# A change to a kernel

A Trainium2 kernel in raw Bass. Each change is traced through the code before it is run; then its result is given, and at the end why.

## The inputs

From the reference program:

~~~python
kernel_name = 'mk_seq_postln_d1_jaxref_r4_b59cee'
_drawn_inputs = setup_inputs
def setup_inputs(seed: int=0):
    np.random.seed(seed)
    _w = jnp.asarray
    def _L0_attn_setup():
        import jax, jax.numpy as jnp
        import numpy as np
        IN_FEATURES = 512
        HEAD_NUM = 64
        D = IN_FEATURES // HEAD_NUM
        SCALE = float(np.sqrt(D))
        key = jax.random.key(seed)
        ks = jax.random.split(key, 9)
        F = IN_FEATURES
        x = jax.random.normal(ks[0], (4, 256, F), dtype=jnp.float32)
        w = lambda k: jax.random.normal(k, (F, F), dtype=jnp.float32) * 0.02
        b = lambda k: jax.random.normal(k, (F,), dtype=jnp.float32) * 0.01
        return {'x': x, 'Wq': w(ks[1]), 'bq': b(ks[2]), 'Wk': w(ks[3]), 'bk': b(ks[4]), 'Wv': w(ks[5]), 'bv': b(ks[6]), 'Wo': w(ks[7]), 'bo': b(ks[8])}
    _L0_attn_in = _L0_attn_setup()
    def _L0_ffn_setup():
        import jax, jax.numpy as jnp
        import numpy as np
        TOPK = 6
        CAP = 256
        ROUTE_SCALE = 1.0
        key = jax.random.key(seed)
        k = jax.random.split(key, 6)
        B, T, C = (2, 512, 512)
        E, H, HS = (64, 64, 128)
        std = 0.01
        return {'x': jax.random.normal(k[0], (B, T, C), jnp.float32), 'w_gate': jax.random.normal(k[1], (C, E), jnp.float32) * std, 'w_shared_up': jax.random.normal(k[2], (C, 2 * HS), jnp.float32) * std, 'w_shared_down': jax.random.normal(k[3], (HS, C), jnp.float32) * std, 'w_up': jax.random.normal(k[4], (E, C, 2 * H), jnp.float32) * std, 'w_down': jax.random.normal(k[5], (E, H, C), jnp.float32) * std}
    _L0_ffn_in = _L0_ffn_setup()
    _d = {'L0_attn_x': _L0_attn_in['x'], 'L0_attn_Wq': _L0_attn_in['Wq'], 'L0_attn_bq': _L0_attn_in['bq'], 'L0_attn_Wk': _L0_attn_in['Wk'], 'L0_attn_bk': _L0_attn_in['bk'], 'L0_attn_Wv': _L0_attn_in['Wv'], 'L0_attn_bv': _L0_attn_in['bv'], 'L0_attn_Wo': _L0_attn_in['Wo'], 'L0_attn_bo': _L0_attn_in['bo'], 'L0_ffn_w_gate': _L0_ffn_in['w_gate'], 'L0_ffn_w_shared_up': _L0_ffn_in['w_shared_up'], 'L0_ffn_w_shared_down': _L0_ffn_in['w_shared_down'], 'L0_ffn_w_up': _L0_ffn_in['w_up'], 'L0_ffn_w_down': _L0_ffn_in['w_down']}
    _x0 = _d['L0_attn_x']
    _d['L0_attn_x'] = jax.random.normal(jax.random.fold_in(jax.random.key(seed), 1), (1, 2048, 512), dtype=_x0.dtype)
    del _x0
    return _d
def setup_inputs(seed=0):
    import zlib
    import numpy as np
    out = dict(_drawn_inputs(seed))
    spreads = {}
    factors = {'L0_attn_Wq': 8.0,
     'L0_attn_bq': 8.0,
     'L0_attn_Wk': 8.0,
     'L0_attn_bk': 8.0,
     'L0_attn_Wv': 7.693,
     'L0_attn_bv': 8.0,
     'L0_attn_Wo': 6.288,
     'L0_attn_bo': 5.907,
     'L0_ffn_w_gate': 8.0,
     'L0_ffn_w_shared_up': 8.0,
     'L0_ffn_w_shared_down': 8.0,
     'L0_ffn_w_up': 8.0,
     'L0_ffn_w_down': 8.0}
    for name, (base, spread) in spreads.items():
        noise = np.random.default_rng([zlib.crc32(name.encode()), seed]).standard_normal(out[name].shape)
        drawn = base * np.exp(spread * noise) if base else spread * noise
        out[name] = jnp.asarray(drawn.astype(out[name].dtype))
    for name, factor in factors.items():
        out[name] = (out[name] * factor).astype(out[name].dtype)
    return out
~~~

## The kernel

This version passes the check below. Parts that the changes do not touch are left out, as marked.

~~~python
from contextlib import ExitStack
import numpy as np
import concourse.bass as bass
from concourse import mybir
F32 = mybir.dt.float32
F32R = mybir.dt.float32r
BF16 = mybir.dt.bfloat16
U32 = mybir.dt.uint32
ALU = mybir.AluOpType
ACT = mybir.ActivationFunctionType
AX = mybir.AxisListType
P = 128
BANK = 512
class Counter:
    def __init__(self, handle):
        self.handle, self.count = handle, 0
    def add(self, n):
        self.count += n
        return (self, self.count)
class Queue:
    def __init__(self):
        self.ops, self.seen = [], {}
    def wait(self, *marks):
        for mark in marks:
            if mark is None:
                continue
            counter, value = mark
            if self.seen.get(id(counter), 0) < value:
                self.seen[id(counter)] = value
                self.ops.append(lambda e, h=counter.handle, v=value: e.wait_ge(h, v))
    def do(self, op, counter=None, by=1):
        if counter is None:
            self.ops.append(op)
            return None
        self.ops.append(lambda e, h=counter.handle: op(e).then_inc(h, by))
        return counter.add(by)
    def run(self, e):
        for op in self.ops:
            op(e)
def build(nc, x, Wq, bq, Wk, bk, Wv, bv, Wo, bo, w_gate, w_sup, w_sdown, w_up, w_down, out):
    _, T, C = x.shape
    D = 64
    H = C // D
    SCALE = float(np.sqrt(8.0))
    E = w_gate.shape[1]
    HE = w_down.shape[1]
    HS = w_sdown.shape[0]
    TOPK, CAP, EPS = 6, 256, 1e-5
    KC = C // P
    NT = T // P
    QC = 256
    QT = QC // P
    NCH = T // QC
    HALF = T // 2
    KT4 = T // P // 4
    SKIP = 1 << 17
    ctx = ExitStack()
    with ctx:
        def sb(name, shape, dt=F32, stack=ctx):
            return stack.enter_context(nc.sbuf_tensor(name, shape, dt))
        def counter(name):
            return Counter(ctx.enter_context(nc.semaphore(name)))
        def hbm(name, shape, dt=F32):
            return nc.dram_tensor(name, shape, dt).ap()
        q_hbm = hbm("q_hbm", (H // 2, 2, P, T))
        x1_hbm = hbm("x1_hbm", (T, C))
        disp_hbm = hbm("disp_hbm", (E * CAP, C))
        y_hbm = hbm("y_hbm", (E * CAP, C))
        slots = [ctx.enter_context(nc.psum_tensor(f"slot{i}", [P, 2 * BANK], F32)) for i in range(3)]
        pv_acc = ctx.enter_context(nc.psum_tensor("pv_acc", [P, BANK], F32))
        misc = ctx.enter_context(nc.psum_tensor("misc", [P, BANK], F32))
        slot_free = [[], [], []]
        slot_turn = [0]
        def take_slot():
            i = slot_turn[0] % 3
            slot_turn[0] += 1
            return i, slots[i]
        ident = sb("ident", [P, P])
        slot_of = sb("slot_of", [P, NT, TOPK], U32)
        weight_of = sb("weight_of", [P, NT, TOPK])
        half_neg = sb("half_neg", [P, 1])
        att = ExitStack()
        rows_first = ExitStack()
        stage = [sb(f"stage{i}", [P, 2, C], F32, rows_first) for i in range(NT // 2)]
        rows_first.close()
        k_stack = sb("k_stack", [P, H, T], F32R, att)
        early = ExitStack()
        raw_k = ExitStack()
# ... lines 89 to 92 left out
        w_raw += [sb(f"w_raw{i}", [P, KC, C], F32, early) for i in (1, 2)]
        q_hi.append(sb("q_hi1", [P, 2 * BANK], F32R, early))
        q_lo.append(sb("q_lo1", [P, 2 * BANK], F32R, early))
        x_lo = sb("x_lo", [P, NT, KC, P], F32R, early)
        early.close()
        v_pair = sb("v_pair", [P, NT, H, P], F32R, att)
        wo_sb = sb("wo_sb", [P, KC, C], F32, att)
        wg_sb = sb("wg_sb", [P, KC, E], F32, att)
        bo_all = sb("bo_all", [P, C], F32, att)
        before = sb("before", [P, P], BF16, att)
        ones_bf = sb("ones_bf", [P, P], BF16, att)
        iota_e = sb("iota_e", [P, E], F32, att)
        count_so_far = sb("count_so_far", [P, E], BF16, att)
        pro = ExitStack()
        x_hi = sb("x_hi", [P, NT, KC, P], F32R, pro)
        w_hi, w_lo = [None] * 2, [None] * 2
        w_hi[0], w_lo[0] = (sb(name, [P, KC, C], F32R, pro) for name in ("w_hi0", "w_lo0"))
        v_rows = ExitStack()
        bv_all = sb("bv_all", [P, C], F32, v_rows)
        v_gap = sb("v_gap", [P, C], F32, v_rows)
        v_plain = [sb(f"v_plain{i}", [P, 2, C], F32, v_rows) for i in range(2)]
        v_rows.close()
        w_hi[1], w_lo[1] = (sb(name, [P, KC, C], F32R, pro) for name in ("w_hi1", "w_lo1"))
        zeros = sb("zeros", [P, C // 2], F32, pro)
        bias_k = sb("bias_k", [P, KC], F32, pro)
        bias_q = sb("bias_q", [P, KC], F32, pro)
        pro.close()
        prob = sb("prob", [P, 2, QT, T], F32, att)
        p_hi = [sb(f"p_hi{i}", [P, 4, QC], F32R, att) for i in range(2)]
        p_lo = [sb(f"p_lo{i}", [P, 4, QC], F32R, att) for i in range(2)]
        q_stack = [sb(f"q_stack{i}", [P, 2, QC], F32R, att) for i in range(2)]
        row_min = sb("row_min", [P, 2, QT, 2], F32, att)
        row_sum = sb("row_sum", [P, 2, QT, 2], F32, att)
        row_inv = sb("row_inv", [P, QT], F32, att)
        scaled = sb("scaled", [P, QC], F32, att)
        moved = sb("moved", [P, QC], F32, att)
        feats = sb("feats", [P, H // 2, QC], F32, att)
        resid = [sb(f"resid{i}", [P, C], F32, att) for i in range(QT)]
        x1 = sb("x1", [P, C], F32, att)
        x1_t = sb("x1_t", [P, KC, P], F32, att)
        small = sb("small", [P, 20], F32, att)
        stats, top_sum, top_f = small[:, 0:6], small[:, 6:7], small[:, 7:13]
        mean_var, rstd = (small[:, 13:15], small[:, 15:17]), (small[:, 17:18], small[:, 18:19])
        score = sb("score", [P, E], F32, att)
        top = sb("top", [P, 8], F32, att)
        top_i = sb("top_i", [P, 8], U32, att)
        onehot = x1_t[:, 0:TOPK * E // P, :].rearrange("p a b -> p (a b)").rearrange("p (k e) -> p k e", e=E)
        picked = sb("picked", [P, E], BF16, att)
        place, over, slot_f = (x1_t[:, KC - 1, 8 * i:8 * i + TOPK] for i in range(3))
        scat = sb("scat", [P, TOPK], U32, att)
        att.close()
        NB, NY = 5, 3
        rows = [sb(f"rows{i}", [P, 2, C]) for i in range(NB)]
        up_w = [sb(f"up_w{i}", [P, KC, 2 * HE]) for i in range(NB)]
        down_w = [sb(f"down_w{i}", [HE, C]) for i in range(NB)]
        sup_w = sb("sup_w", [P, KC, 2 * HS])
        sdown_w = sb("sdown_w", [HS, C])
        rows_t = [sb(f"rows_t{i}", [P, KC, CAP]) for i in range(2)]
        gate_e = [sb(f"gate_e{i}", [P, CAP]) for i in range(2)]
        gate_g = [sb(f"gate_g{i}", [P, CAP]) for i in range(2)]
        hid = [sb(f"hid{i}", [P, CAP]) for i in range(2)]
        y_out = [sb(f"y_out{i}", [P, 2, C]) for i in range(NY)]
        base = sb("base", [P, NT, C])
        NG, NF = 24, 4
        got = [sb(f"got{i}", [P, C]) for i in range(NG)]
        f_stats = sb("f_stats", [P, 2, 6])
        f_mv = sb("f_mv", [P, NT, 2])
        f_rstd = sb("f_rstd", [P, NT])
        final = [sb(f"final{i}", [P, C]) for i in range(NF)]
        pe, act, dve, pool, sp = Queue(), Queue(), Queue(), Queue(), Queue()
        c_pe = {n: counter(f"pe_{n}") for n in ("fill", "scores", "turned", "pv", "misc")}
        c_act = {n: counter(f"act_{n}") for n in ("hi", "exp", "misc")}
        c_dve = {n: counter(f"dve_{n}") for n in ("min", "lo", "chain")}
        c_pool = {n: counter(f"pool_{n}") for n in ("const", "chain", "lo")}
        d = {n: counter(f"dma_{n}") for n in (
            "wk", "wq", "wv", "bias", "bv", "once", "zero", "qst0", "qst1", "moved", "feats", "resid0", "resid1", "sup", "x0", "x1", "x2", "x3", "x4", "x5", "x6", "x7",
            "q0", "q1", "st", "r0", "r1", "r2", "r3", "r4", "y0", "y1", "y2", "o0", "o1", "o2", "o3")}
        d_got = [counter(f"dma_got{i}") for i in range(NG)]
        def chain(op):
            dve.wait((c_dve["chain"], c_dve["chain"].count))
            return dve.do(op, c_dve["chain"])
        def pool_chain(op):
            pool.wait((c_pool["chain"], c_pool["chain"].count))
            return pool.do(op, c_pool["chain"])
        def bank_product(dst, pairs, start=True, stop=True):
            for n, (a, b) in enumerate(pairs[:-1]):
                pe.do(lambda e, a=a, b=b, n=n: e.matmul(dst, a, b, start=start and n == 0, stop=False))
            a, b = pairs[-1]
            return lambda e: e.matmul(dst, a, b, start=start and len(pairs) == 1, stop=stop)
# ... lines 182 to 196 left out
        def w_view(w):
            return w.rearrange("(k p) n -> p k n", p=P)
        x_rows = x.rearrange("b (g t p) n -> (b g) p t n", t=2, p=P)
        def load_x(groups):
            return [sp.do(lambda e, g=g: e.dma_start(stage[g][:, :, :], x_rows[g]), d[f"x{g}"], 16) for g in groups]
# ... lines 202 to 207 left out
        wv_in = sp.do(lambda e: e.dma_start(w_raw[2][:, :, :], w_view(Wv)), d["wv"], 16)
        def split_weights(i, landed, *free):
            act.wait(landed, *free)
            rounded = act.do(lambda e: e.activation(w_hi[i % 2][:, :, :], w_raw[i][:, :, :], ACT.Copy), c_act["hi"])
            dve.wait(rounded)
            return dve.do(lambda e: e.tensor_tensor(
                w_lo[i % 2][:, :, :], w_raw[i][:, :, :], w_hi[i % 2][:, :, :].bitcast(F32), ALU.subtract), c_dve["lo"])
        w_split = []
        for g in range(NT // 2):
# ... lines 217 to 231 left out
            x_split = dve.do(lambda e, view=view, tiles=tiles: e.tensor_tensor(
                x_lo[:, tiles, :, :], view, x_hi[:, tiles, :, :].bitcast(F32), ALU.subtract), c_dve["lo"])
            slot_free[i] = [x_split]
            if g == 4:
                w_split.append(split_weights(0, wk_in))
        sp.wait(zeros_ready)
        zero_row = zeros[:, :].unsqueeze(1).to_broadcast([P, 4, C // 2])
        disp_pieces = disp_hbm.rearrange("(g p t) (u n) -> g p (t u) n", p=P, t=2, u=2)
        zero_pieces = [lambda e, g=g: e.dma_start(disp_pieces[g], zero_row) for g in range(E * CAP // (P * 2))]
        def zero_some(count):
            for _ in range(count):
                if zero_pieces:
                    sp.do(zero_pieces.pop(0), d["zero"], 16)
        q_stored = [None] * 2
        def three_products(a, b):
            return [(a[0], b[0]), (a[0], b[1]), (a[1], b[0])]
        for n_w, (name, bias) in enumerate((("k", bias_k), ("q", bias_q))):
            for pair in range(H // 2):
                for g in range(T // (2 * BANK)):
# ... lines 251 to 260 left out
                    if name == "k":
                        zero_some(4)
                        for odd in range(2):
# ... lines 264 to 268 left out
                            slot_free[i] = [dve.do(lambda e, h=h, hi=hi, lo=lo, slot=slot, tok=tok, bias=bias, pair=pair:
                                                  e.scalar_tensor_tensor(
                                out=k_stack[lo, h, tok], in0=slot[hi, :], scalar=bias[hi, pair:pair + 1],
                                in1=k_stack[hi, h, tok].bitcast(F32), op0=ALU.add, op1=ALU.subtract), c_dve["lo"])]
                    else:
                        zero_some(2)
# ... lines 275 to 279 left out
                        slot_free[i] = [dve.do(lambda e, slot=slot, bias=bias, pair=pair, qh=qh, ql=ql: e.scalar_tensor_tensor(
                            out=ql[:, :], in0=slot[:, :], scalar=bias[:, pair:pair + 1],
                            in1=qh[:, :].bitcast(F32), op0=ALU.add, op1=ALU.subtract), c_dve["lo"])]
                        sp.wait(*slot_free[i])
                        for part, src in ((0, qh), (1, ql)):
                            q_stored[g % 2] = sp.do(lambda e, src=src, part=part, pair=pair, tok=tok: e.dma_start(
                                q_hbm[pair, part, :, tok], src[:, :].bitcast(F32)), d[f"qst{g % 2}"], 16)
                if (name, pair) == ("k", 0):
                    w_split.append(split_weights(1, wq_in))
            if name == "k":
                w_split.append(split_weights(2, wv_in, made))
                for a, b in ((wo_sb[:, :, :], w_view(Wo)), (wg_sb[:, :, :], w_view(w_gate)),
                             (bo_all[:, :], bo.partition_broadcast(P))):
# ... lines 293 to 296 left out
        for g in range(NT // 2):
# ... lines 298 to 317 left out
            for t in range(2):
                src = vp[:, t, :].rearrange("p (h c) -> p h c", h=H)
                op = (lambda e, g=g, t=t, src=src: e.tensor_tensor(
                    v_pair[:, 2 * g + t, :, D:P], src, v_pair[:, 2 * g + t, :, 0:D].bitcast(F32), ALU.subtract))
                v_split[g % 2].append(dve.do(op, c_dve["lo"]) if t else pool_chain(op))
        def phase_end():
            marks = [(c, c.count) for c in (*c_pe.values(), *c_act.values(), *c_dve.values(), *c_pool.values(),
                                            *d.values()) if c.count]
            for q in (pe, act, dve, pool, sp):
                q.wait(*marks)
        groups = [(c, h) for c in range(NCH) for h in range(H)]
        q_in, q_read = {}, [None] * 2
        lowest, exp_done, t_read, hi_done, lo_done, pv_read = {}, {}, {}, {}, {}, [None] * 2
        copy_read = {}
        misc_free = [None]
        pv_free = [None]
        def load_q(m):
            c, h = groups[m]
            sp.wait(q_read[m % 2])
            src = q_hbm[h // 2, :, (h % 2) * D:(h % 2 + 1) * D, c * QC:(c + 1) * QC].rearrange("s c q -> c s q")
            for half in (slice(0, D), slice(D, P)):
                q_in[m] = sp.do(lambda e, half=half: e.dma_start(q_stack[m % 2][half, :, :].bitcast(F32), src),
                                d[f"q{m % 2}"], 16)
        def scores(m, u):
            c, h = groups[m]
            half, j = divmod(u, QT)
            i, slot = take_slot()
            pe.wait(q_in[m])
# ... lines 346 to 359 left out
        def keep_scores(m, u, i, slot, made):
            half, j = divmod(u, QT)
            dve.wait(made, t_read.get((m - 2, half)), copy_read.get((m - 2, half)))
            first = 3.0e38 if half == 0 else row_min[:, m % 2, j, 0:1]
            if half:
                dve.wait((c_dve["min"], c_dve["min"].count))
            low = dve.do(lambda e: e.tensor_scalar(
                prob[:, m % 2, j, half * HALF:(half + 1) * HALF], slot[:, :], -1.0 / SCALE, first, ALU.mult, ALU.min,
                accum_out=row_min[:, m % 2, j, half:half + 1]), c_dve["min"])
            slot_free[i] = [low]
            lowest[m, j] = low
        def raise_exp(m, u):
            half, j = divmod(u, QT)
            act.wait(lowest[m, j])
            exp_done[m, j, half] = act.do(lambda e: e.activation(
                prob[:, m % 2, j, half * HALF:(half + 1) * HALF], prob[:, m % 2, j, half * HALF:(half + 1) * HALF],
                ACT.Exp, bias=row_min[:, m % 2, j, 1:2], scale=-1.0,
                accum_out=row_sum[:, m % 2, j, half:half + 1]), c_act["exp"])
        def turn(m, u):
            i, slot = take_slot()
            view = slot[:, :].rearrange("p (t q) -> p t q", t=4)
            pe.wait(*slot_free[i], *(exp_done[m, j, u // 2] for j in range(QT)))
            b = u % 2
            for t in range(4):
                for j in range(QT):
                    op = (lambda e, t=t, j=j: e.transpose(
                        view[:, t, j * P:(j + 1) * P], prob[:, m % 2, j, (4 * u + t) * P:(4 * u + t + 1) * P],
                        ident[:, :]))
                    if (t % 2, j) == (1, QT - 1):
                        made = pe.do(op, c_pe["turned"])
                    else:
# ... lines 391 to 396 left out
            if u % 2:
# ... lines 398 to 401 left out
                lo_done[b, 1] = copy_read[m, u // 2] = pool.do(lambda e, two=two: e.tensor_tensor(
                    p_lo[b][:, two, :], copy, p_hi[b][:, two, :].bitcast(F32), ALU.subtract), c_pool["lo"])
            t_read[m, u // 2] = made
            return i, view
        def split_lo(u, i, view):
            b = u % 2
            for half in range(2 - u % 2):
                dve.wait(hi_done[b, half])
                two = slice(2 * half, 2 * half + 2)
                lo_done[b, half] = dve.do(lambda e, two=two: e.tensor_tensor(
                    p_lo[b][:, two, :], view[:, two, :], p_hi[b][:, two, :].bitcast(F32), ALU.subtract), c_dve["lo"])
            slot_free[i] = [lo_done[b, 0], slot_free[i][0] if u % 2 else lo_done[b, 1]]
        def times_v(m, u):
# ... lines 415 to 429 left out
        inv_done = {}
        inverted = {}
        def invert_sums(m):
            dve.wait(*(exp_done[m, j, 1] for j in range(QT)))
            chain(lambda e: e.tensor_tensor(row_inv[:, :], row_sum[:, m % 2, :, 0], row_sum[:, m % 2, :, 1], ALU.add))
            inverted[m] = chain(lambda e: e.reciprocal(row_inv[:, :], row_inv[:, :]))
        def spread_inverse(m):
            pe.wait(inverted[m], misc_free[0])
            for j in range(QT):
                made = pe.do(lambda e, j=j: e.transpose(
                    misc[:, j * P:(j + 1) * P], row_inv[:, j:j + 1].to_broadcast([P, P]), ident[:, :]), c_pe["misc"])
            act.wait(made, feats_done.get(m - 1))
            inv_done[m] = act.do(lambda e: e.activation(scaled[:, :], misc[:, 0:QC], ACT.Copy), c_act["misc"])
            misc_free[0] = inv_done[m]
        feats_read, feats_done, moved_done = [None], {}, [None]
        def finish_group(m):
            dve.wait(inv_done[m], pv_read[1], moved_done[0])
            pv_free[0] = done = dve.do(lambda e: e.tensor_tensor(
                scaled[:, :], pv_acc[:, 0:QC], scaled[:, :], ALU.mult), c_dve["chain"])
            sp.wait(done)
            return done, sp.do(lambda e: e.dma_start(moved[0:D, :], scaled[D:P, :]), d["moved"], 16)
        def join_halves(m, done, lo_in):
            pair, odd = divmod(groups[m][1], 2)
            target = moved[0:D, :] if odd else feats[0:D, pair, :]
            pool.wait(done, lo_in, feats_read[0])
            moved_done[0] = feats_done[m] = pool_chain(lambda e: e.tensor_tensor(
                target, scaled[0:D, :], moved[0:D, :], ALU.add))
            if odd:
                sp.wait(feats_done[m])
                moved_done[0] = feats_done[m] = sp.do(lambda e: e.dma_start(
                    feats[D:P, pair, :], target), d["feats"], 16)
        x_tiles = x.rearrange("b (t p) n -> (b t) p n", p=P)
        x1_stored, scattered, counted = [None], [None], [None]
        scat_counters = [counter("dma_scat")]
        resid_free = [None] * QT
        resid_in, biased = {}, {}
        def load_resid(c):
            for j in range(QT):
                sp.wait(resid_free[j])
                resid_in[j] = sp.do(lambda e, j=j: e.dma_start(resid[j][:, :], x_tiles[c * QT + j]), d[f"resid{j}"], 16)
        def bias_resid(j):
            pool.wait(resid_in[j])
            biased[j] = pool_chain(lambda e: e.tensor_tensor(resid[j][:, :], resid[j][:, :], bo_all[:, :], ALU.add))
        def chunk_end(c):
            def steps(count):
                yield from [None] * (2 * count)
            def project(j):
                pe.wait(feats_done[c * H + H - 1], feats_done[c * H + H - 2], misc_free[0])
                made = pe.do(bank_product(misc[:, :], [
                    (feats[:, k, j * P:(j + 1) * P], wo_sb[:, k, :]) for k in range(KC)]), c_pe["misc"])
                feats_read[0] = made
                return made
            def add_resid(j, made):
                dve.wait(made, biased[j])
                misc_free[0] = chain(lambda e: e.tensor_tensor(resid[j][:, :], misc[:, :], resid[j][:, :], ALU.add))
            def measure(j):
                chain(lambda e: e.bn_stats(stats[:, :], resid[j][:, :]))
                chain(lambda e: e.bn_aggr(mean_var[j][:, :], stats[:, :]))
                return chain(lambda e: e.tensor_scalar(mean_var[j][:, 1:2], mean_var[j][:, 1:2], EPS, None, ALU.add))
            def root(j, var):
                pool.wait(var)
                return pool_chain(lambda e: e.tensor_tensor(rstd[j][:, :], mean_var[j][:, 1:2], half_neg[:, :], ALU.pow))
            def dispatch(t, j, rooted):
                dve.wait(rooted, scattered[0], x1_stored[0])
                normed = resid_free[j] = chain(lambda e: e.tensor_scalar(
                    x1[:, :], resid[j][:, :], mean_var[j][:, 0:1], rstd[j][:, 0:1], ALU.subtract, ALU.mult))
                sp.wait(normed)
                x1_stored[0] = sp.do(lambda e: e.dma_start(x1_hbm[t * P:(t + 1) * P, :], x1[:, :]), d["st"], 16)
                yield
                pe.wait(normed, misc_free[0])
                for k in range(KC):
                    made = pe.do(lambda e, k=k: e.transpose(
                        misc[:, k * P:(k + 1) * P], x1[:, k * P:(k + 1) * P], ident[:, :]), c_pe["misc"])
                yield
                act.wait(made, (c_dve["chain"], c_dve["chain"].count))
                misc_free[0] = flipped = act.do(lambda e: e.activation(
                    x1_t[:, :, :], misc[:, :].rearrange("p (k q) -> p k q", k=KC), ACT.Copy), c_act["misc"])
                yield
                pe.wait(flipped, misc_free[0])
                gated = made = pe.do(bank_product(misc[:, 0:E], [(x1_t[:, k, :], wg_sb[:, k, :]) for k in range(KC)]),
                                     c_pe["misc"])
                yield
                act.wait(made, (c_dve["chain"], c_dve["chain"].count))
                misc_free[0] = raised = act.do(lambda e: e.activation(score[:, :], misc[:, 0:E], ACT.Exp, scale=-1.0),
                                               c_act["misc"])
                yield from steps(1)
                dve.wait(raised)
                chain(lambda e: e.tensor_scalar(score[:, :], score[:, :], 1.0, None, ALU.add))
                chain(lambda e: e.reciprocal(score[:, :], score[:, :]))
                yield from steps(1)
                chain(lambda e: e.max(top[:, :], score[:, :]))
                chain(lambda e: e.max_index(top_i[:, :], top[:, :], score[:, :]))
                chain(lambda e: e.tensor_copy(top_f[:, :], top_i[:, 0:TOPK]))
                yield from steps(1)
                dve.wait(gated)
                chain(lambda e: e.tensor_tensor(
                    onehot[:, :, :], iota_e[:, :].unsqueeze(1).to_broadcast([P, TOPK, E]),
                    top_f[:, :].unsqueeze(2).to_broadcast([P, TOPK, E]), ALU.is_equal))
                yield from steps(1)
                dve.wait(counted[0])
                mask = chain(lambda e: e.tensor_reduce(
                    picked[:, :], onehot[:, :, :].rearrange("p k e -> p e k"), AX.X, ALU.max))
                yield
                pe.wait(mask, misc_free[0], counted[0])
                made = pe.do(bank_product(misc[:, 0:E], [
                    (before[:, :], picked[:, :]), (ones_bf[:, :], count_so_far[:, :])]), c_pe["misc"])
                yield
                pool.wait(made, mask)
                counted[0] = pool_chain(lambda e: e.tensor_tensor(
                    count_so_far[:, :], count_so_far[:, :], picked[:, :], ALU.add))
                dve.wait(made)
                misc_free[0] = chain(lambda e: e.tensor_tensor(
                    onehot[:, :, :], onehot[:, :, :], misc[:, 0:E].unsqueeze(1).to_broadcast([P, TOPK, E]), ALU.mult))
                yield from steps(1)
                chain(lambda e: e.tensor_reduce(place[:, :], onehot[:, :, :], AX.X, ALU.add))
                yield from steps(1)
                chain(lambda e: e.tensor_scalar(over[:, :], place[:, :], float(CAP), float(SKIP), ALU.is_ge, ALU.mult))
                chain(lambda e: e.scalar_tensor_tensor(out=slot_f[:, :], in0=top_f[:, :], scalar=float(CAP),
                                                       in1=place[:, :], op0=ALU.mult, op1=ALU.add))
                to_go = chain(lambda e: e.tensor_tensor(scat[:, :], slot_f[:, :], over[:, :], ALU.add))
                pool.wait(to_go, normed, (d["zero"], d["zero"].count))
                for k in range(TOPK):
                    scattered[0] = pool.do(lambda e, k=k: e.indirect_dma_start(
                        disp_hbm, bass.IndirectOffsetOnAxis(scat[:, k:k + 1], 0), x1[:, :], None,
                        bounds_check=E * CAP - 1, oob_is_err=False), scat_counters[0], 16)
                    if k == 1:
                        chain(lambda e: e.tensor_scalar(over[:, :], place[:, :], float(CAP - 1), None, ALU.min))
                        chain(lambda e: e.scalar_tensor_tensor(
                            out=slot_of[:, t, :], in0=top_f[:, :], scalar=float(CAP), in1=over[:, :],
                            op0=ALU.mult, op1=ALU.add))
                        chain(lambda e: e.tensor_reduce(top_sum[:, :], top[:, 0:TOPK], AX.X, ALU.add))
                    if k == 3:
                        chain(lambda e: e.reciprocal(top_sum[:, :], top_sum[:, :]))
                        chain(lambda e: e.tensor_scalar(top[:, 0:TOPK], top[:, 0:TOPK], top_sum[:, 0:1], None, ALU.mult))
                        chain(lambda e: e.scalar_tensor_tensor(
                            out=weight_of[:, t, :], in0=place[:, :], scalar=float(CAP), in1=top[:, 0:TOPK],
                            op0=ALU.is_lt, op1=ALU.mult))
                    if k % 2:
                        yield from steps(1)
            yield from steps(2)
            yield
            made = project(0)
            yield
            add_resid(0, made)
            yield from steps(1)
            var = measure(0)
            yield
            made = project(1)
            yield
            add_resid(1, made)
            rooted = root(0, var)
            yield from steps(1)
            rooted, rooted_1 = rooted, root(1, measure(1))
            yield from dispatch(c * QT, 0, rooted)
            yield from steps(1)
            yield from dispatch(c * QT + 1, 1, rooted_1)
        side_work = []
        def side_step():
            while side_work:
                try:
                    next(side_work[0])
                    return
                except StopIteration:
                    side_work.pop(0)
        sp.wait(added, (d["qst0"], d["qst0"].count), (d["qst1"], d["qst1"].count))
        load_q(0)
        load_q(1)
        phase_end()
        pe.wait(once_in)
        pool.wait(once_in)
        STEPS, LAG = 4, 6
        later = []
        last = len(groups) * STEPS
        for s in range(last + LAG + 2):
            m, u = divmod(s - LAG, STEPS)
            mv, uv = divmod(s - LAG - 1, STEPS)
            if 0 <= s - LAG < last:
                turned_quad = turn(m, u)
            if s < last:
                made_scores = scores(s // STEPS, s % STEPS)
                if s % STEPS == STEPS - 1 and s // STEPS + 2 < len(groups):
                    load_q(s // STEPS + 2)
            side_step()
            if 0 <= s - LAG < last:
                split_lo(u, *turned_quad)
            if LAG < s <= last + LAG:
                times_v(mv, uv)
                if uv == STEPS - 1:
                    later.append((s + 1, lambda mv=mv, halves=finish_group(mv): join_halves(mv, *halves)))
                    chunk, head = groups[mv]
                    if head == H - 3:
                        load_resid(chunk)
                        later.append((s + 2, lambda: bias_resid(0)))
                        later.append((s + 4, lambda: bias_resid(1)))
                    if head == H - 1:
                        side_work.append(chunk_end(chunk))
            if s < last:
                keep_scores(s // STEPS, s % STEPS, *made_scores)
            if 3 <= s < last + 3:
                raise_exp(*divmod(s - 3, STEPS))
            if 0 <= s - LAG < last and u == 1:
                invert_sums(m)
            for due, step in [x for x in later if x[0] == s]:
                step()
            side_step()
            if 0 <= s - LAG < last and u == 2:
                spread_inverse(m)
        phase_end()
        sup_in = None
        for a, b in ((sup_w[:, :, :], w_view(w_sup)), (sdown_w[:, :], w_sdown)):
            sup_in = sp.do(lambda e, a=a, b=b: e.dma_start(a, b), d["sup"], 16)
        x1_rows = x1_hbm.rearrange("(g t p) n -> g p t n", t=2, p=P)
        disp_rows = disp_hbm.rearrange("(g t p) n -> g p t n", t=2, p=P)
        y_rows = y_hbm.rearrange("(g t p) n -> g p t n", t=2, p=P)
        items = [("shared", g) for g in range(NT // 2)] + [("expert", e) for e in range(E)]
        rows_in, rows_done, turned_in, up_done, hid_done = {}, {}, {}, {}, {}
        y_stored = [None] * NY
        up_bank, up_free = [pv_acc, misc], [pv_free[0], None]
        def load_rows(n):
            kind, g = items[n]
            b = n % NB
            if n >= NB:
                sp.wait(*rows_done[n - NB])
            src = x1_rows if kind == "shared" else disp_rows
            if kind == "expert":
                sp.do(lambda e: e.dma_start(up_w[b][:, :, :], w_up[g].rearrange("(k p) n -> p k n", p=P)), d[f"r{b}"], 16)
                sp.do(lambda e: e.dma_start(down_w[b][:, :], w_down[g]), d[f"r{b}"], 16)
                sp.wait(scattered[0])
            else:
                sp.wait(x1_stored[0])
            rows_in[n] = sp.do(lambda e: e.dma_start(rows[b][:, :, :], src[g]), d[f"r{b}"], 16)
        def flip_rows(n):
# ... lines 662 to 677 left out
        def up(n):
# ... lines 679 to 689 left out
            else:
                bank = up_bank[o]
                pe.wait(up_free[o])
                up_done[n] = made = pe.do(bank_product(bank[:, 0:CAP], [
                    (up_w[b][:, k, :], rt[:, k, :]) for k in range(KC)]), c_pe["fill"])
                rows_done[n].append(made)
                width, gate, value = HE, bank[0:HE, 0:CAP], bank[HE:2 * HE, 0:CAP]
            act.wait(made, hid_done.get(n - 2))
            bent = act.do(lambda e: e.activation(gate_e[o][0:width, :], gate, ACT.Tanh, scale=0.5), c_act["exp"])
            dve.wait(bent, down_done.get(n - 2))
            chain(lambda e: e.scalar_tensor_tensor(out=gate_g[o][0:width, :], in0=gate_e[o][0:width, :], scalar=1.0,
                                                   in1=gate, op0=ALU.add, op1=ALU.mult))
            hid_done[n] = chain(lambda e: e.scalar_tensor_tensor(
                out=hid[o][0:width, :], in0=gate_g[o][0:width, :], scalar=0.5, in1=value, op0=ALU.mult, op1=ALU.mult))
            if kind == "shared":
                slot_free[i] = [hid_done[n]]
# ... lines 706 to 708 left out
        def down(n):
# ... lines 710 to 718 left out
            down_done[n] = made
            rows_done[n].append(made)
            if kind == "shared":
                dve.wait(made)
# ... lines 723 to 725 left out
                slot_free[i] = [added]
                rows_done[n].append(added)
                return
            dve.wait(made, y_stored[y])
# ... lines 730 to 735 left out
        N = len(items)
        AHEAD, SIDE = NB - 1, 4
        CLEAR = NCH - 1
        def beside(count):
            for _ in range(count):
                side_step()
# ... lines 742 to 760 left out
        pool.wait(*((c, c.count) for c in (*c_pe.values(), *c_act.values(), *c_dve.values(), *c_pool.values())))
        got_free, got_in = [None] * NG, {}
        out_tiles = out.rearrange("b (t p) n -> (b t) p n", p=P)
        def gather(t):
            for k in range(TOPK):
                for u in (t, t + 1):
                    g = (u * TOPK + k) % NG
                    pool.wait(got_free[g])
                    got_in[u, k] = pool.do(lambda e, g=g, k=k, u=u: e.indirect_dma_start(
                        got[g][:, :], None, y_hbm, bass.IndirectOffsetOnAxis(slot_of[:, u, k:k + 1], 0),
                        bounds_check=E * CAP - 1, oob_is_err=False), d_got[g], 16)
        def add_up(t, t2):
            summed = {t: (c_dve["chain"], c_dve["chain"].count)}
            summed[t2] = summed[t]
            for k in range(TOPK):
                for u in (t, t2):
                    g = (u * TOPK + k) % NG
                    dve.wait(got_in[u, k], summed[u])
                    got_free[g] = summed[u] = dve.do(lambda e, g=g, k=k, u=u: e.scalar_tensor_tensor(
                        out=base[:, u, :], in0=got[g][:, :], scalar=weight_of[:, u, k:k + 1], in1=base[:, u, :],
                        op0=ALU.mult, op1=ALU.add), c_dve["chain"])
            for u in (t, t2):
                chain(lambda e, u=u: e.bn_stats(f_stats[:, u % 2, :], base[:, u, :]))
                chain(lambda e, u=u: e.bn_aggr(f_mv[:, u, :], f_stats[:, u % 2, :]))
            return chain(lambda e: e.tensor_scalar(f_mv[:, t:t + 2, 1], f_mv[:, t:t + 2, 1], EPS, None, ALU.add))
        def take_root(t, var):
            pool.wait(var)
            return pool_chain(lambda e: e.tensor_tensor(
                f_rstd[:, t:t + 2], f_mv[:, t:t + 2, 1], half_neg[:, :].to_broadcast([P, 2]), ALU.pow))
        def store_normed(t, root):
            for u in (t, t + 1):
                b = u % NF
                dve.wait(root, (d[f"o{b}"], d[f"o{b}"].count))
                normed = dve.do(lambda e, u=u, b=b: e.tensor_scalar(
                    final[b][:, :], base[:, u, :], f_mv[:, u, 0:1], f_rstd[:, u:u + 1], ALU.subtract, ALU.mult),
                    c_dve["chain"])
                sp.wait(normed)
                sp.do(lambda e, u=u, b=b: e.dma_start(out_tiles[u], final[b][:, :]), d[f"o{b}"], 16)
        gather(0)
        var = None
        for t in range(0, NT, 2):
            if t:
                root = take_root(t - 2, var)
            if t + 2 < NT:
                gather(t + 2)
            var = add_up(t, t + 1)
            if t:
                store_normed(t - 2, root)
        store_normed(NT - 2, take_root(NT - 2, var))
        sp.wait(*((c, c.count) for c in (*d.values(), *d_got, *scat_counters)))
        block = ctx.enter_context(nc.Block())
# ... lines 812 to 816 left out
_INS = ["L0_attn_x", "L0_attn_Wq", "L0_attn_bq", "L0_attn_Wk", "L0_attn_bk", "L0_attn_Wv", "L0_attn_bv",
        "L0_attn_Wo", "L0_attn_bo", "L0_ffn_w_gate", "L0_ffn_w_shared_up", "L0_ffn_w_shared_down",
        "L0_ffn_w_up", "L0_ffn_w_down"]
_OUTS = [((1, 2048, 512), "float32")]
def kernel(**inputs):
    import concourse.bacc as _bacc
    from concourse.bass_utils import run_bass_kernel_spmd as _run
    nc = _bacc.Bacc("TRN2", target_bir_lowering=False, num_devices=1)
    arrays, args = {}, []
    for name in _INS:
# ... lines 827 to 831 left out
        args.append(nc.dram_tensor(f"in_{name}", a.shape, mybir.dt.from_np(a.dtype), kind="ExternalInput").ap())
    for i, (shape, dtype) in enumerate(_OUTS):
        dt = mybir.dt.from_np(np.dtype(dtype))
        args.append(nc.dram_tensor(f"out_{i}", shape, dt, kind="ExternalOutput").ap())
# ... lines 836 to 839 left out
~~~

## The check

Each version is built for the chip and then run in the instruction-level simulator with its race detector on. The run must end, and the outputs must be finite and agree with the reference within bounds. A version can fail by a data race, a semaphore race, a deadlock, NaN or inf, wrong values, a read of memory that it has not written, or a refusal by the build. The simulator fills memory that was never written with NaN and refuses most reads of bytes that still belong to an earlier tile. The race detector takes semaphore waits and drains, with what follows from them, as order. Queue order serves between TensorE's matmuls and transposes, except in the row-tile case below; on another engine it does not order a compute instruction's write after an earlier compute instruction's read, whatever the distance. It also counts as data races, when nothing orders them, two engines on one PSUM bank and 32-partition quadrant, reads included; two matmuls from different row tiles of one tiling mode into one bank and quadrant; and two Pool instructions in which different Q7 cores both read or both write the same 16 partitions, the cores being counted from each operand's start partition. A wait on an engine's compute instruction covers its earlier compute instructions. Most reads of SBUF or PSUM bytes last written under another tensor's name are refused, padding included.

## Change 1, to the kernel above

~~~diff
--- before.py
+++ after.py
@@ -1,4 +1,5 @@
 from contextlib import ExitStack
+from itertools import zip_longest
 import numpy as np
 import concourse.bass as bass
 from concourse import mybir
@@ -128,17 +129,16 @@
         moved = sb("moved", [P, QC], F32, att)
         feats = sb("feats", [P, H // 2, QC], F32, att)
         resid = [sb(f"resid{i}", [P, C], F32, att) for i in range(QT)]
-        x1 = sb("x1", [P, C], F32, att)
         x1_t = sb("x1_t", [P, KC, P], F32, att)
-        small = sb("small", [P, 20], F32, att)
+        small = sb("small", [P, 40], F32, att)
         stats, top_sum, top_f = small[:, 0:6], small[:, 6:7], small[:, 7:13]
+        place, over, slot_f = (small[:, 19 + 7 * i:19 + 7 * i + TOPK] for i in range(3))
         mean_var, rstd = (small[:, 13:15], small[:, 15:17]), (small[:, 17:18], small[:, 18:19])
         score = sb("score", [P, E], F32, att)
         top = sb("top", [P, 8], F32, att)
         top_i = sb("top_i", [P, 8], U32, att)
         onehot = x1_t[:, 0:TOPK * E // P, :].rearrange("p a b -> p (a b)").rearrange("p (k e) -> p k e", e=E)
         picked = sb("picked", [P, E], BF16, att)
-        place, over, slot_f = (x1_t[:, KC - 1, 8 * i:8 * i + TOPK] for i in range(3))
         scat = sb("scat", [P, TOPK], U32, att)
         att.close()
         NB, NY = 5, 3
@@ -461,11 +461,11 @@
         x_tiles = x.rearrange("b (t p) n -> (b t) p n", p=P)
         x1_stored, scattered, counted = [None], [None], [None]
         scat_counters = [counter("dma_scat")]
-        resid_free = [None] * QT
+        resid_free = [[]] * QT
         resid_in, biased = {}, {}
         def load_resid(c):
             for j in range(QT):
-                sp.wait(resid_free[j])
+                sp.wait(*resid_free[j])
                 resid_in[j] = sp.do(lambda e, j=j: e.dma_start(resid[j][:, :], x_tiles[c * QT + j]), d[f"resid{j}"], 16)
         def bias_resid(j):
             pool.wait(resid_in[j])
@@ -490,11 +490,12 @@
                 pool.wait(var)
                 return pool_chain(lambda e: e.tensor_tensor(rstd[j][:, :], mean_var[j][:, 1:2], half_neg[:, :], ALU.pow))
             def dispatch(t, j, rooted):
-                dve.wait(rooted, scattered[0], x1_stored[0])
-                normed = resid_free[j] = chain(lambda e: e.tensor_scalar(
-                    x1[:, :], resid[j][:, :], mean_var[j][:, 0:1], rstd[j][:, 0:1], ALU.subtract, ALU.mult))
+                dve.wait(rooted)
+                x1 = resid[j]
+                normed = chain(lambda e: e.tensor_scalar(
+                    x1[:, :], x1[:, :], mean_var[j][:, 0:1], rstd[j][:, 0:1], ALU.subtract, ALU.mult))
                 sp.wait(normed)
-                x1_stored[0] = sp.do(lambda e: e.dma_start(x1_hbm[t * P:(t + 1) * P, :], x1[:, :]), d["st"], 16)
+                stored = x1_stored[0] = sp.do(lambda e: e.dma_start(x1_hbm[t * P:(t + 1) * P, :], x1[:, :]), d["st"], 16)
                 yield
                 pe.wait(normed, misc_free[0])
                 for k in range(KC):
@@ -529,6 +530,7 @@
                 dve.wait(counted[0])
                 mask = chain(lambda e: e.tensor_reduce(
                     picked[:, :], onehot[:, :, :].rearrange("p k e -> p e k"), AX.X, ALU.max))
+                yield from steps(1)
                 yield
                 pe.wait(mask, misc_free[0], counted[0])
                 made = pe.do(bank_product(misc[:, 0:E], [
@@ -541,8 +543,10 @@
                 misc_free[0] = chain(lambda e: e.tensor_tensor(
                     onehot[:, :, :], onehot[:, :, :], misc[:, 0:E].unsqueeze(1).to_broadcast([P, TOPK, E]), ALU.mult))
                 yield from steps(1)
+                dve.wait(scattered[0])
                 chain(lambda e: e.tensor_reduce(place[:, :], onehot[:, :, :], AX.X, ALU.add))
-                yield from steps(1)
+                yield
+                yield "x1_t is free"
                 chain(lambda e: e.tensor_scalar(over[:, :], place[:, :], float(CAP), float(SKIP), ALU.is_ge, ALU.mult))
                 chain(lambda e: e.scalar_tensor_tensor(out=slot_f[:, :], in0=top_f[:, :], scalar=float(CAP),
                                                        in1=place[:, :], op0=ALU.mult, op1=ALU.add))
@@ -566,6 +570,7 @@
                             op0=ALU.is_lt, op1=ALU.mult))
                     if k % 2:
                         yield from steps(1)
+                resid_free[j] = [scattered[0], stored]
             yield from steps(2)
             yield
             made = project(0)
@@ -579,10 +584,16 @@
             add_resid(1, made)
             rooted = root(0, var)
             yield from steps(1)
-            rooted, rooted_1 = rooted, root(1, measure(1))
-            yield from dispatch(c * QT, 0, rooted)
-            yield from steps(1)
-            yield from dispatch(c * QT + 1, 1, rooted_1)
+            var = measure(1)
+            first = dispatch(c * QT, 0, rooted)
+            for said in first:
+                yield
+                if said:
+                    break
+                if var:
+                    rooted, var = root(1, var), None
+            for _ in zip_longest(first, dispatch(c * QT + 1, 1, rooted)):
+                yield
         side_work = []
         def side_step():
             while side_work:
@@ -617,10 +628,10 @@
                 if uv == STEPS - 1:
                     later.append((s + 1, lambda mv=mv, halves=finish_group(mv): join_halves(mv, *halves)))
                     chunk, head = groups[mv]
-                    if head == H - 3:
-                        load_resid(chunk)
-                        later.append((s + 2, lambda: bias_resid(0)))
-                        later.append((s + 4, lambda: bias_resid(1)))
+                    if head == H - 2:
+                        later.append((s + 1, lambda chunk=chunk: load_resid(chunk)))
+                        later.append((s + 4, lambda: bias_resid(0)))
+                        later.append((s + 5, lambda: bias_resid(1)))
                     if head == H - 1:
                         side_work.append(chunk_end(chunk))
             if s < last:
~~~

### Trace

1. Hunks in order.
- An import of `zip_longest` is added.
- `x1` is dropped. `small` grows to 40 columns. `place`, `over`, `slot_f` move from `x1_t` into `small`.
- `resid_free` becomes a list of marks per j, and `load_resid` waits on all of them.
- `dispatch` normalises `resid[j]` in place, loses its DVE waits on `scattered[0]` and `x1_stored[0]`, and names its store mark `stored`.
- Two yields are added after `mask`. A DVE wait on `scattered[0]` is put before the `place` reduce. A marked yield follows.
- `resid_free[j] = [scattered[0], stored]` is set at the end of `dispatch`.
- `chunk_end` overlaps the tail of dispatch 0 with dispatch 1.
- `load_resid` moves to head H-2, one step later, and the bias steps move to s+4 and s+5.

2. Space and columns. `place` is small[19:25], `over` 26:32, `slot_f` 33:39, all below 40 and clear of `rstd` at 17:19. The total shrinks by 2048 B and grows by 80 B. Each of the three is written before it is read. The in-place `tensor_scalar` reads and writes equal addresses on DVE, which is legal.

3. Yield numbering. `steps(1)` gives 2 yields. In `chunk_end` there are 12 yields before `measure(1)`: 4, 1, 1, 2, 1, 1, 2. In `dispatch`: store 1, transposes 2, flip 3, gate 4, exp 5-6, reciprocal 7-8, top 9-10, onehot 11-12, mask 13-15, count product 16, mult 17-18, place 19, marked 20, then 21-26 in the scatter loop. Dispatch 0 therefore occupies calls 13 to 32 and dispatch 1 calls 33 to 58. `resid_free[1]` is set by call 59.

4. Can `spread_inverse` overwrite `misc` between a product and its reader? It runs at s%4 = 0 after the second `side_step`. `chunk_end` is appended at s with (s-7)%4 = 3, so s%4 = 2, and call 1 is that step's second one. The overwrites fall after calls 5, 13, 21, 29, 37, 45, 53. Producers with a reader one call later are 6, 10, 14, 16, 28, 34, 36, 48. None coincides. At 29 and 37 the reader has already set `misc_free[0]`, which PE awaits.

5. Overlapped scratch. Call 33 runs the rest of dispatch 0 up to scatters 0 and 1, then dispatch 1's normalise. Call 35 runs `weight_of` first, then the flip into `x1_t`, which awaits the current chain count. `place` is outside `x1_t`, so this overwrites nothing live. Dispatch 1 writes `top` in call 41 and dispatch 0 last reads it in call 35. `score` is written by ACT in call 37 behind the chain count. These close.

6. `scat`: dispatch 1 reaches `dve.wait(scattered[0])` in call 51, when the mark is dispatch 0's sixth scatter. The later `scat` write is on the same DVE chain. The scatter DMAs of dispatch 1 follow `to_go`, so scatter counts of the two dispatches do not mix either.

7. `rooted`: dispatch 0 has bound its argument before `rooted, var = root(1, var), None` rebinds the name at the first trip. `root(1)` writes `rstd[1]`, a different column. Dispatch 1 receives that mark.

8. The `st` semaphore. The removed `dve.wait(rooted, scattered[0], x1_stored[0])` had kept normalise 1, and with it store 1, behind the completion of store 0. The new code has `dve.wait(rooted)` only. For chunk 0, store 0 takes `st` to 16 and store 1 to 32. SP issues store 1 after `sp.wait(normed)`, which follows DVE work on `resid[1]`; what DVE awaited by then is chain, PE, ACT and Pool marks, and through `moved_done[0]` in `finish_group` also the mark of a `feats` DMA. Does any of them imply store 0 landed? No printed line waits on `st` between the two issues.

9. Who waits on the middle value? `resid_free[0] = [scattered[0], stored]` holds the local `stored` of dispatch 0, value 16. `load_resid(1)` does `sp.wait(*resid_free[0])`, that is `scat >= 96` and `st >= 16`. If nothing orders store 1 behind store 0, its increments can meet `st >= 16` while store 0 is unfinished. The Trainium skill's DMA page says each engine posts its own increment, that completion is not FIFO per issuing engine, and that two DMAs in flight on one semaphore make such a wait pass early. The scatter wait counts scatters, not stores. For chunk 3 the pair of values is 112 and 128. The last `load_resid`, chunk 7, waits on 208 against a possible 224. Unless something orders the stores, the wait is ambiguous in every chunk from 1 on.

10. Is `resid_free[1]` set in time? Let `chunk_end(c)` be appended at step A. Head H-2 of the next chunk is 7 groups later, at A+28, and `load_resid` is due at A+29, before that step's second call. Calls made by then: 1 at A, 56 over A+1..A+28, 1 at A+29, total 58. `resid_free[1]` needs call 59. `load_resid(1)` thus reads `[]` for j=1, and later chunks read marks from two chunks back. The load of `resid[1]` then has no wait on dispatch 1's scatters, issued in calls 53, 55, 57, whose DMAs read `resid[1]`, nor on store 1. Pool's later chain marks give issue order only. This is a data race too, right behind the wait of step 9 on the SP queue.

11. Bias timing: load at s+1, `bias_resid(0)` at s+4, `bias_resid(1)` at s+5, `add_resid(0)` at call 7, which is step s+7 since `chunk_end` is appended at s+4. `biased` is fresh at both uses.

12. The unprinted parts of `down`, `flip_rows`, `kernel`, `scores`, `times_v` and `turn` do not decide this. The shown SP lines between the stores have no `st` wait.

13. Weighing. Two possible faults are in view. The `st` wait, ambiguous if the two stores are unordered, comes first, in `load_resid(1)` for j=0. The unguarded load of `resid[1]` follows it on the same queue and is the alternative report. Neither depends on values. The forecast is a semaphore race on `st`, with a data race on `resid[1]` next.

Verdict before the run: it fails with a semaphore race (chance of passing: 6 in 100).

### Result

The version failed with a data race.

~~~text
RaceCondition: Single-core race (core 0)
WRITE(resid1) without proper synchronization with prior op READ(resid1) that updates dma_scat to 192, but this WRITE only waited on dma_scat >= 96. Both are SDMA packets (numbered per (queue, engine) ring, over the whole run, in the order their producers registered them): prior is packets on SWDGE queue 0 (qPoolDynamic) engines 0,1,2,3,4,5,6,7,8,9,10,11,12,13,14,15 (#11 on engine 0); current is packets on HWDGE queue of SP (qSPDynamicHW) engines 0,1,2,3,4,5,6,7,8,9,10,11,12,13,14,15 (#162 on engine 0): different DMA queues, and nothing but a waited semaphore orders packets across queues. Remed [cut]
Prior Instruction I-1294 :  PL DMACopy out=[dt.float32@disp_hbm_set:[[512, 16384], [1, 512]]] in=[dt.float32@resid1_set:[[512, 128], [1, 512]], dt.uint32@scat_set+5:[[6, 128], [1, 1]], R[Pool_val_16383_1292]] queue=qPoolDynamic mode=Copy oob_is_err=False cce_op=AluOpType.bypass single_packet=False ant_dge_precooked=False  update:S[dma_scat]+=16
Current Instruction I-292 :  SP DMACopy out=[dt.float32@resid1_set:[[512, 128], [1, 512]]] in=[dt.float32@in_L0_attn_x_set+196608:[[512, 128], [1, 512]]] queue=qSPDynamicHW mode=Copy oob_is_err=True cce_op=AluOpType.bypass single_packet=False ant_dge_precooked=True  update:S[dma_resid1]+=16
~~~

## Trying a fix

Step 10 found this: `load_resid(1)`, j=1 (offset 196608, tile 3), follows call 58, but `resid_free[1]` is set in call 59, so SP holds only 96 of 192 on `dma_scat`. Assignment beside the scatters suffices. Step 9's `st` wait perhaps needs store order too.

~~~diff
--- before.py
+++ after.py
@@ -495,5 +495,5 @@
                 normed = chain(lambda e: e.tensor_scalar(
                     x1[:, :], x1[:, :], mean_var[j][:, 0:1], rstd[j][:, 0:1], ALU.subtract, ALU.mult))
-                sp.wait(normed)
+                sp.wait(normed, x1_stored[0])
                 stored = x1_stored[0] = sp.do(lambda e: e.dma_start(x1_hbm[t * P:(t + 1) * P, :], x1[:, :]), d["st"], 16)
                 yield
@@ -569,7 +569,7 @@
                             out=weight_of[:, t, :], in0=place[:, :], scalar=float(CAP), in1=top[:, 0:TOPK],
                             op0=ALU.is_lt, op1=ALU.mult))
+                    resid_free[j] = [scattered[0], stored]
                     if k % 2:
                         yield from steps(1)
-                resid_free[j] = [scattered[0], stored]
             yield from steps(2)
             yield
~~~

The final assignment now falls in call 57, before the load after call 58, so SP waits for 192 and for store 1. Each store is issued only after the previous one has landed, which makes every `st` value unambiguous. Both new waits name marks recorded earlier, so no cycle arises, and space is unchanged. The margin is one call. What remains is a fault hidden in later chunks or in the left-out end of the last one. Chance of passing: 87 in 100.

The patched version passed the check.

The run confirms that the patched version passes; it was not run on a chip. Moving `resid_free[j]` cures the fault, though only one call ahead of the load. The added wait on `x1_stored[0]` is more order than this fault needs. The claim that the `st` wait "needs store order too" is not proven.

## Why change 1 failed

The rule that decides is that a DMA which overwrites a buffer needs a waited mark that covers the completion of the DMA that reads it on another queue. The message states it, and the Trainium skill's DMA page gives completion semaphores as the ordering a kernel has. A chip could therefore scatter the next chunk's rows into `disp_hbm`. Before the change a separate `x1` was the scatter source, rewritten only after `dve.wait(rooted, scattered[0], x1_stored[0])`.

The trace in hindsight. Step 13 went wrong. Step 10 had the reported fault with the right counts, yet step 13 put the `st` wait first.

Steps 8 and 9 do not show an ambiguous count. Nor do they show a hazard to the data in `resid[0]`. The failing run named the j = 1 load and its scatters, not `st`. Within one ring, a later packet's write comes after an earlier packet's read. Store 0 and the j = 0 load are both issued from SP over the same 128 partitions of `resid[0]`, so each part of the load likely follows the store's read of those bytes on the same ring.

The scatters have no such help, since they run on the queue of Pool. The patched version orders the stores as well, so its pass does not tell whether the `st` wait alone would have been refused.

What separated the two loads was printed: the empty list of `[[]] * QT` gives no wait at all, against readers on another queue. Step 3 ends dispatch 0 at call 32, but its tail runs on beside dispatch 1 in calls 33 to 39, as step 5 assumes.

To carry over. When a buffer becomes a DMA source inside a generator, count the calls to the line that records its free mark and to the next load. As a hazard to the data, an absent mark against a DMA on another queue should rank above an ambiguous count between DMAs of one queue, where ring order may already keep the later write behind the earlier read. An ambiguous count still has to be judged as a semaphore race.
